# A change to a kernel

A Trainium2 kernel in raw Bass. Each change is traced through the code before it is run; then its result is given, and at the end why.

## The inputs

From the reference program:

~~~python
kernel_name = 'mk_macaron_d1_jaxref_r8_368061'
_drawn_inputs = setup_inputs
def setup_inputs(seed: int=0):
    np.random.seed(seed)
    _w = jnp.asarray
    def _L0_attn_setup():
        import jax, jax.numpy as jnp
        import numpy as np
        B, T, D = (8, 512, 128)
        def log_g(x):
            return jnp.where(x >= 0, jnp.log(jnp.maximum(x, 0) + 0.5), -jax.nn.softplus(-x))
        key = jax.random.key(seed)
        kx, kf, ki, kh = jax.random.split(key, 4)
        s = 1.0 / np.sqrt(D).astype(np.float32)
        return {'x': jax.random.normal(kx, (B, T, D), dtype=jnp.float32), 'Wf': jax.random.normal(kf, (D, D), dtype=jnp.float32) * s, 'Wi': jax.random.normal(ki, (D, D), dtype=jnp.float32) * s, 'Wh': jax.random.normal(kh, (D, D), dtype=jnp.float32) * s}
    _L0_attn_in = _L0_attn_setup()
    def _L0_ffn_setup():
        import jax, jax.numpy as jnp
        import numpy as np
        EPS = 1e-08
        def _ternary_linear(x, w):
            alpha = jnp.mean(jnp.abs(w))
            w_t = jnp.sign(w) * (jnp.abs(w) > 0.5 * alpha).astype(w.dtype)
            w_q = w + jax.lax.stop_gradient(w_t - w)
            d = x.shape[-1]
            rms = jnp.sqrt(jnp.sum(x * x, axis=-1, keepdims=True)) / jnp.sqrt(jnp.asarray(d, x.dtype))
            x_norm = x / (rms + EPS)
            return jnp.einsum('bsd,fd->bsf', x_norm, w_q)
        key = jax.random.key(seed)
        k1, k2, k3 = jax.random.split(key, 3)
        d_model, d_ff = (128, 512)
        B, S = (4, 512)
        x = jax.random.normal(k1, (B, S, d_model), dtype=jnp.float32)
        w_up = jax.random.normal(k2, (d_ff, d_model), dtype=jnp.float32) * 0.02
        w_down = jax.random.normal(k3, (d_model, d_ff), dtype=jnp.float32) * 0.02
        return {'x': x, 'w_up': w_up, 'w_down': w_down}
    _L0_ffn_in = _L0_ffn_setup()
    _d = {'L0_attn_x': _L0_attn_in['x'], 'L0_attn_Wf': _L0_attn_in['Wf'], 'L0_attn_Wi': _L0_attn_in['Wi'], 'L0_attn_Wh': _L0_attn_in['Wh'], 'L0_ffn_w_up': _L0_ffn_in['w_up'], 'L0_ffn_w_down': _L0_ffn_in['w_down']}
    _x0 = _d['L0_attn_x']
    _d['L0_attn_x'] = jax.random.normal(jax.random.fold_in(jax.random.key(seed), 1), (32, 256, 128), dtype=_x0.dtype)
    del _x0
    return _d
def setup_inputs(seed=0):
    import zlib
    import numpy as np
    out = dict(_drawn_inputs(seed))
    spreads = {}
    factors = {}
    for name, (base, spread) in spreads.items():
        noise = np.random.default_rng([zlib.crc32(name.encode()), seed]).standard_normal(out[name].shape)
        drawn = base * np.exp(spread * noise) if base else spread * noise
        out[name] = jnp.asarray(drawn.astype(out[name].dtype))
    for name, factor in factors.items():
        out[name] = (out[name] * factor).astype(out[name].dtype)
    return out
~~~

## The kernel

This version passes the check below.

~~~python
from contextlib import ExitStack
import concourse.bass as bass
from concourse import mybir
F32 = mybir.dt.float32
F16 = mybir.dt.float16
BF16 = mybir.dt.bfloat16
ALU = mybir.AluOpType
ACT = mybir.ActivationFunctionType
AXIS = mybir.AxisListType
P = 128
TILES = 4
GT = TILES * P
LN_EPS = 1e-5
RMS_EPS = 1e-8
H_SPLIT = 0.5
XN_SPLIT = 4096.0
POOL_TILES = 2
HALF = P // 2
OFF_DIAGONAL = -float(2 ** 60)
def build_macaron(nc, x_in, w_f, w_i, w_h, w_up, w_down, x_out):
    batch, seq, d = x_in.shape
    dff = w_up.shape[0]
    chunks = dff // P
    tiles = batch * seq // P
    groups = tiles // TILES
    assert d == P and chunks == 4 and GT % seq == 0 and groups % 2 == 0
    x_src = x_in.rearrange("b s d -> (b s) d").rearrange("(n p) d -> p n d", p=P)
    x_dst = x_out.rearrange("b s d -> (b s) d").rearrange("(n p) d -> p n d", p=P)
    with ExitStack() as ctx:
        def sb(name, shape, dt=F32):
            return ctx.enter_context(nc.sbuf_tensor(name, shape, dt))
        def sem(name):
            return ctx.enter_context(nc.semaphore(name))
        X = sb("X", [P, tiles, d])
        ident = sb("ident", [P, P])
        ident16 = sb("ident16", [P, P], BF16)
        off_diag = sb("off_diag", [P, TILES, HALF], BF16)
        ones = sb("ones", [P, P])
        half = sb("half", [P, 4 * TILES])
        minus_half = sb("minus_half", [P, TILES])
        up_raw = sb("up_raw", [P, chunks, d])
        down_raw = sb("down_raw", [P, dff])
        gate_raw = sb("gate_raw", [P, 3, d])
        below = sb("below", [P, dff])
        up_t = sb("up_t", [P, dff])
        down_t = sb("down_t", [P, dff])
        abs_sum = sb("abs_sum", [P, 2])
        limit = sb("limit", [P, 4])
        up_w = sb("up_w", [P, dff], F16)
        down_w = sb("down_w", [P, chunks, d], F16)
        down_w_half = sb("down_w_half", [P, chunks, d], F16)
        gate_w = sb("gate_w", [P, 3, d])
        st = sb("st", [P, 3, 2, TILES, 6])
        mv = [sb(f"mv{l}", [P, tiles, 3]) for l in range(3)]
        neg_mean = [sb(f"neg_mean{l}", [P, tiles]) for l in range(3)]
        shift = sb("shift", [P, tiles])
        rstd = [sb(f"rstd{l}", [P, tiles]) for l in range(3)]
        var_eps = sb("var_eps", [P, 2, TILES])
        root = [sb(f"root{l}", [P, 2, 2 * TILES, 2]) for l in range(3)]
        den = [sb(f"den{l}", [P, 2, 2 * TILES]) for l in range(3)]
        xn = sb("xn", [P, 2, TILES, d])
        xt_hi = sb("xt_hi", [P, 2, GT], F16)
        xt_lo = sb("xt_lo", [P, 2, GT], F16)
        h_hi = sb("h_hi", [P, 2, chunks, GT], F16)
        h_lo = sb("h_lo", [P, 2, chunks, GT], F16)
        square_junk = sb("square_junk", [P, 2, TILES, P], BF16)
        ssq = sb("ssq", [P, 2, TILES])
        rms = sb("rms", [P, 2, TILES])
        rms_den = sb("rms_den", [P, 4, TILES])
        y_scale = sb("y_scale", [P, 2, TILES])
        xt = sb("xt", [P, 2, GT])
        sig_h = sb("sig_h", [P, 2, GT])
        sig_i = sb("sig_i", [P, 2, GT])
        cand = sb("cand", [P, 2, GT])
        inject = sb("inject", [P, 2, GT])
        hidden = sb("hidden", [P, 2, GT])
        T = ctx.enter_context(nc.psum_tensor("T", [P, GT], F32))
        G = ctx.enter_context(nc.psum_tensor("G", [P, TILES, P], F32))
        U01 = ctx.enter_context(nc.psum_tensor("U01", [P, 2, GT], F32))
        U23 = ctx.enter_context(nc.psum_tensor("U23", [P, 2, GT], F32))
        Y = ctx.enter_context(nc.psum_tensor("Y", [P, 2, TILES, d], F32))
        U = [U01, U23]
        Z = [[U01[:, 0, :], U01[:, 1, :], U23[:, 0, :]],
             [U23[:, 1, :], Y[:, 0].rearrange("p t d -> p (t d)"), Y[:, 1].rearrange("p t d -> p (t d)")]]
        O = G
        x_loaded = [sem(f"x_loaded{g}") for g in range(groups)]
        x_stored = sem("x_stored")
        w_up_loaded, w_down_loaded, w_gate_loaded = sem("w_up_loaded"), sem("w_down_loaded"), sem("w_gate_loaded")
        consts_set, ident_zero = sem("consts_set"), sem("ident_zero")
        wsum_done, wtotal_done, limit_done = sem("wsum_done"), sem("wtotal_done"), sem("limit_done")
        mask_done = sem("mask_done")
        below_done, ternary_done = sem("below_done"), sem("ternary_done")
        w_turned, w_taken = sem("w_turned"), sem("w_taken")
        stats_done = [sem(f"stats_done{l}") for l in range(3)]
        mv_done = [sem(f"mv_done{l}") for l in range(3)]
        var_set = [sem(f"var_set{l}") for l in range(3)]
        root_done = [sem(f"root_done{l}") for l in range(3)]
        den_done = [sem(f"den_done{l}") for l in range(3)]
        rstd_done = [sem(f"rstd_done{l}") for l in range(3)]
        shift_done, xn_act_ready = sem("shift_done"), sem("xn_act_ready")
        xn_ready, xt_ready, xt_taken, hi_ready = sem("xn_ready"), sem("xt_ready"), sem("xt_taken"), sem("hi_ready")
        up_ready, gelu_done = sem("up_ready"), sem("gelu_done")
        h_hi_done, h_lo_done, w_halved = sem("h_hi_done"), sem("h_lo_done"), sem("w_halved")
        gram_done, ssq_done, rms_ready = sem("gram_done"), sem("ssq_done"), sem("rms_ready")
        rms_den_done, y_scale_done = sem("rms_den_done"), sem("y_scale_done")
        down_done, ffn_added = sem("down_done"), sem("ffn_added")
        gate_ready, sig_done, cand_done = sem("gate_ready"), sem("sig_done"), sem("cand_done")
        inject_done, scan_done = sem("inject_done"), sem("scan_done")
        turned_back, rnn_added = sem("turned_back"), sem("rnn_added")
        block = ctx.enter_context(nc.Block())
        def cols(g, n=TILES):
            return slice(g * TILES, g * TILES + n)
        def links(l):
            singles = 4 if l == 0 else groups
            return [(l, g, 1) for g in range(singles)] + [(l, g, 2) for g in range(singles, groups, 2)]
        def link_of(l, g):
            return next(i for i, (_, first, n) in enumerate(links(l)) if first <= g < first + n)
        def by_both(n):
            return groups + 2 <= n < 2 * groups
        def of_ffn(F):
            return F % groups
        @block.sync
        def _(sp):
            for g in range(groups):
                if g == 2:
                    sp.wait_ge(w_up_loaded, 16)
                    sp.wait_ge(w_down_loaded, 16)
                sp.dma_start(X[:, cols(g), :], x_src[:, cols(g), :]).then_inc(x_loaded[g], 16)
            for g in range(groups):
                sp.wait_ge(ffn_added, groups + g + 1)
                sp.dma_start(x_dst[:, cols(g), :], X[:, cols(g), :]).then_inc(x_stored, 16)
            sp.wait_ge(x_stored, 16 * groups)
        @block.gpsimd
        def _(pool):
            eng = nc.gpsimd
            eng.memset(ident[:], 0.0).then_inc(ident_zero, 1)
            eng.memset(ones[:], 1.0).then_inc(consts_set, 1)
            eng.memset(half[:], 0.5).then_inc(consts_set, 1)
            eng.memset(minus_half[:], -0.5).then_inc(consts_set, 1)
            pool.wait_ge(ident_zero, 1)
            eng.affine_select(out=ident[:], in_=ident[:], compare_op=ALU.not_equal, fill=1.0, base=0,
                              pattern=[[-1, P]], channel_multiplier=1).then_inc(consts_set, 1)
            def gram_constants():
                eng.memset(ident16[:], 0.0).then_inc(ident_zero, 1)
                eng.memset(off_diag[:], OFF_DIAGONAL).then_inc(ident_zero, 1)
                pool.wait_ge(ident_zero, 3)
                eng.affine_select(out=ident16[:], in_=ident16[:], compare_op=ALU.not_equal, fill=1.0, base=0,
                                  pattern=[[-1, P]], channel_multiplier=1).then_inc(consts_set, 1)
                for n in range(2):
                    eng.affine_select(out=off_diag[:], in_=off_diag[:], compare_op=ALU.not_equal, fill=0.0, base=-n * HALF,
                                      pattern=[[0, TILES], [-1, HALF]], channel_multiplier=1).then_inc(mask_done, 1)
                    pool.wait_ge(mask_done, n + 1)
            def ln_roots(i, l, first, n):
                w, par = n * TILES, i % 2
                pool.wait_ge(mv_done[l], i + 1)
                eng.tensor_scalar(mv[l][:, cols(first, w), 2], mv[l][:, cols(first, w), 1], RMS_EPS ** 2, LN_EPS * RMS_EPS ** 2,
                                  ALU.mult, ALU.add).then_inc(var_set[l], 1)
                eng.tensor_scalar(neg_mean[l][:, cols(first, w)], mv[l][:, cols(first, w), 0], -1.0, 1.0,
                                  ALU.mult, ALU.mult).then_inc(var_set[l], 1)
                pool.wait_ge(var_set[l], 2 * (i + 1))
                eng.tensor_tensor(root[l][:, par, 0:w, :], mv[l][:, cols(first, w), 1:3], half[:, 0:2 * w].rearrange("p (t e) -> p t e", e=2),
                                  ALU.pow).then_inc(root_done[l], 1)
                pool.wait_ge(root_done[l], i + 1)
                eng.tensor_tensor(den[l][:, par, 0:w], root[l][:, par, 0:w, 0], root[l][:, par, 0:w, 1],
                                  ALU.add).then_inc(den_done[l], 1)
            def rnn_scales(g):
                pool.wait_ge(var_set[1], 2 * (g + 1))
                eng.tensor_tensor(rstd[1][:, cols(g)], var_eps[:, g % 2, :], minus_half[:],
                                  ALU.pow).then_inc(rstd_done[1], 1)
                pool.wait_ge(rstd_done[1], g + 1)
                eng.tensor_tensor(shift[:, cols(g)], neg_mean[1][:, cols(g)], rstd[1][:, cols(g)],
                                  ALU.mult).then_inc(shift_done, 1)
            def norm(n):
                l, g = divmod(n, groups)
                pool.wait_ge(rstd_done[l], link_of(l, g) + 1)
                if n >= 2:
                    pool.wait_ge(xt_ready, n - 1)
                for t in range(POOL_TILES if by_both(n) else TILES):
                    c = g * TILES + t
                    m = eng.tensor_scalar(xn[:, n % 2, t, :], X[:, c, :], neg_mean[l][:, c:c + 1], rstd[l][:, c:c + 1],
                                          ALU.add, ALU.mult)
                m.then_inc(xn_ready, 1)
            def rms_step(F):
                par = F % 2
                pool.wait_ge(ssq_done, F + 1)
                eng.tensor_tensor(rms[:, par, :], ssq[:, par, :], half[:, 0:TILES], ALU.pow).then_inc(rms_ready, 1)
                pool.wait_ge(rms_ready, F + 1)
                eng.tensor_scalar(rms_den[:, F % 4, :], rms[:, par, :], 2.0 / dff ** 0.5, 2.0 * H_SPLIT * RMS_EPS,
                                  ALU.mult, ALU.add).then_inc(rms_den_done, 1)
            def inject_step(g):
                pool.wait_ge(cand_done, g + 1)
                pool.wait_ge(sig_done, 3 * g + 2)
                if g >= 2:
                    pool.wait_ge(scan_done, g - 1)
                eng.tensor_tensor(inject[:, g % 2, :], sig_i[:, g % 2, :], cand[:, g % 2, :], ALU.mult).then_inc(inject_done, 1)
            gram_constants()
            ln_roots(0, *links(0)[0])
            norm(0)
            ln_roots(1, *links(0)[1])
            norm(1)
            ln_roots(2, *links(0)[2])
            for s in range(0, 3 * groups):
                k, r, q = s, s - groups, s - 2 * groups
                if 0 <= k - 2 < groups:
                    rms_step(k - 2)
                if 0 <= q - 2 < groups:
                    rms_step(q - 2 + groups)
                if s + 2 < 3 * groups:
                    norm(s + 2)
                if 0 <= r < groups:
                    inject_step(r)
                if 0 <= s - 12 < groups:
                    rnn_scales(s - 12)
                if k == 0:
                    ln_roots(3, *links(0)[3])
                if k + 4 < groups and k % 2 == 1:
                    ln_roots(link_of(0, k + 3), *links(0)[link_of(0, k + 3)])
                if 0 <= s - 28 < groups:
                    ln_roots(link_of(2, s - 28), *links(2)[link_of(2, s - 28)])
            rms_step(2 * groups - 2)
            rms_step(2 * groups - 1)
        @block.scalar
        def _(act):
            eng = nc.scalar
            eng.dma_start(up_raw[:], w_up.rearrange("(c p) d -> p c d", p=P)).then_inc(w_up_loaded, 16)
            eng.dma_start(down_raw[:], w_down).then_inc(w_down_loaded, 16)
            for n, w in enumerate((w_h, w_i, w_f)):
                eng.dma_start(gate_raw[:, n, :], w).then_inc(w_gate_loaded, 16)
            act.preload_act_table(ACT.Gelu)
            def high_part(F):
                n = F if F < groups else F + groups
                act.wait_ge(xt_ready, n + 1)
                if F >= 2:
                    act.wait_ge(up_ready, 2 * F - 2)
                eng.mul(xt_hi[:, F % 2, :], T[:], XN_SPLIT).then_inc(hi_ready, 1)
            def rnn_moments(g):
                act.wait_ge(mv_done[1], g + 1)
                if g >= 2:
                    act.wait_ge(rstd_done[1], g - 1)
                eng.activation(var_eps[:, g % 2, :], mv[1][:, cols(g), 1], ACT.Copy, bias=LN_EPS).then_inc(var_set[1], 1)
                eng.mul(neg_mean[1][:, cols(g)], mv[1][:, cols(g), 0], -1.0).then_inc(var_set[1], 1)
            def norm_tile(n, t):
                g = n - groups
                act.wait_ge(shift_done, g + 1)
                act.wait_ge(xt_ready, n - 1)
                c = g * TILES + t
                eng.activation(xn[:, n % 2, t, :], X[:, c, :], ACT.Identity, bias=shift[:, c:c + 1],
                               scale=rstd[1][:, c:c + 1]).then_inc(xn_act_ready, 1)
            def gelu(F, part):
                act.wait_ge(up_ready, 2 * F + part + 1)
                eng.activation(U[part][:], U[part][:], ACT.Gelu, scale=1.0 / XN_SPLIT).then_inc(gelu_done, 1)
            def h_high(F, part):
                act.wait_ge(gelu_done, 2 * F + part + 1)
                if F >= 2:
                    act.wait_ge(down_done, F - 1)
                eng.mul(h_hi[:, F % 2, 2 * part:2 * part + 2, :], U[part][:], H_SPLIT).then_inc(h_hi_done, 1)
            def copy_turned(g):
                act.wait_ge(xt_ready, groups + g + 1)
                if g >= 2:
                    act.wait_ge(gate_ready, 3 * (g - 1))
                eng.copy(xt[:, g % 2, :], T[:]).then_inc(xt_taken, 1)
            def gate(g, n):
                act.wait_ge(gate_ready, 3 * g + n + 1)
                if n == 1 and g >= 2:
                    act.wait_ge(inject_done, g - 1)
                out = (sig_h[:, g % 2, :], sig_i[:, g % 2, :], Z[g % 2][2])[n]
                eng.activation(out, Z[g % 2][n], ACT.Sigmoid).then_inc(sig_done, 1)
            def turned(n):
                if groups <= n < 2 * groups:
                    copy_turned(n - groups)
                elif n < 3 * groups:
                    high_part(n if n < groups else n - groups)
            def sum_squares(F):
                act.wait_ge(gram_done, F + 1)
                if F >= 2:
                    act.wait_ge(rms_ready, F - 1)
                for t in range(TILES):
                    m = eng.activation(square_junk[:, F % 2, t, 0:HALF], G[:, t, 0:HALF], ACT.Relu, accum_out=ssq[:, F % 2, t:t + 1])
                m.then_inc(ssq_done, 1)
            def ffn(F, n_next):
                gelu(F, 0)
                turned(n_next)
                h_high(F, 0)
                gelu(F, 1)
                h_high(F, 1)
                if F not in (0, groups):
                    sum_squares(F - 1)
            act.wait_ge(w_turned, 1)
            eng.copy(up_w[:], Y[:, 0].rearrange("p t d -> p (t d)")).then_inc(w_taken, 1)
            high_part(0)
            act.wait_ge(w_turned, 2)
            eng.copy(gate_w[:], G[:, 0:3, :]).then_inc(w_taken, 1)
            for k in range(groups):
                if k == 1:
                    act.wait_ge(w_turned, 3)
                    eng.copy(down_w[:], Y[:, 1]).then_inc(w_taken, 1)
                ffn(k, k + 1)
                if k >= 11:
                    rnn_moments(k - 11)
            act.preload_act_table(ACT.Sigmoid)
            for r in range(groups):
                turned(groups + r + 1)
                if by_both(groups + r + 2):
                    norm_tile(groups + r + 2, 2)
                gate(r, 0)
                gate(r, 1)
                if by_both(groups + r + 2):
                    norm_tile(groups + r + 2, 3)
                gate(r, 2)
                if r == 0:
                    sum_squares(groups - 1)
                if r + 5 < groups:
                    rnn_moments(r + 5)
            act.preload_act_table(ACT.Gelu)
            for k in range(groups):
                ffn(groups + k, 2 * groups + k + 1)
            sum_squares(2 * groups - 1)
        @block.tensor
        def _(pe):
            pe.wait_ge(consts_set, 4)
            pe.wait_ge(wsum_done, 2)
            pe.matmul(G[:, 0, 0:2], ones[:], abs_sum[:], start=True, stop=True).then_inc(wtotal_done, 1)
            pe.wait_ge(ternary_done, 1)
            for c in range(chunks):
                m = pe.transpose(Y[:, 0, c, :], up_t[:, c * P:(c + 1) * P], ident[:])
            m.then_inc(w_turned, 1)
            def turn(n):
                pe.wait_ge(xn_ready, n + 1)
                if by_both(n):
                    pe.wait_ge(xn_act_ready, 2 * (n - groups - 1))
                if n >= 1:
                    pe.wait_ge(xt_taken, n)
                for t in range(TILES):
                    m = pe.transpose(T[:, t * P:(t + 1) * P], xn[:, n % 2, t, :], ident[:])
                m.then_inc(xt_ready, 1)
            def up(F, part):
                n = F if F < groups else F + groups
                if part == 0:
                    pe.wait_ge(xt_taken, n + 1)
                if F == 0:
                    pe.wait_ge(w_taken, 1)
                elif F == groups:
                    pe.wait_ge(sig_done, 3 * groups - 4 + 2 * part)
                    pe.wait_ge(cand_done, groups - 1 + part)
                    if part == 1:
                        pe.wait_ge(scan_done, groups - 1)
                else:
                    pe.wait_ge(h_lo_done, 2 * F + part - 1)
                for c in range(2):
                    f0 = (2 * part + c) * P
                    pe.matmul(U[part][:, c, :], up_w[:, f0:f0 + P], xt_hi[:, F % 2, :], start=True, stop=False)
                    m = pe.matmul(U[part][:, c, :], up_w[:, f0:f0 + P], xt_lo[:, F % 2, :], start=False, stop=True)
                m.then_inc(up_ready, 1)
            def gram(F):
                par = F % 2
                pe.wait_ge(h_lo_done, 2 * F + 2)
                if F == 0:
                    pe.wait_ge(consts_set, 5)
                    pe.wait_ge(mask_done, 2)
                    pe.wait_ge(w_taken, 2)
                elif F == groups:
                    pe.wait_ge(rnn_added, groups)
                if F >= 1:
                    pe.wait_ge(ssq_done, F)
                for n in range(2):
                    pe.matmul(G[n * HALF:(n + 1) * HALF, :, 0:HALF], ident16[:, n * HALF:(n + 1) * HALF], off_diag[:],
                              start=True, stop=False, tile_position=(0, n * HALF))
                for t in range(TILES):
                    for c in range(chunks):
                        last = t == TILES - 1 and c == chunks - 1
                        for right in (h_hi, h_lo):
                            for n in range(2):
                                i = slice(t * P + n * HALF, t * P + (n + 1) * HALF)
                                m = pe.matmul(G[n * HALF:(n + 1) * HALF, t, 0:HALF], h_hi[:, par, c, i], right[:, par, c, i],
                                              start=False, stop=last and right is h_lo, tile_position=(0, n * HALF))
                m.then_inc(gram_done, 1)
            def down(F):
                par = F % 2
                if F == 0:
                    pe.wait_ge(w_halved, 1)
                if F >= 2:
                    pe.wait_ge(ffn_added, F - 1)
                for t in range(TILES):
                    for c in range(chunks):
                        for part, w in ((h_hi, down_w), (h_lo, down_w_half)):
                            m = pe.matmul(Y[:, par, t, :], part[:, par, c, t * P:(t + 1) * P], w[:, c, :],
                                          start=(c == 0 and part is h_hi), stop=(c == chunks - 1 and part is h_lo))
                m.then_inc(down_done, 1)
            def gates(g):
                pe.wait_ge(xt_taken, groups + g + 1)
                if g >= 2:
                    pe.wait_ge(cand_done, g - 1)
                    pe.wait_ge(sig_done, 3 * (g - 1))
                    pe.wait_ge(scan_done, g - 1)
                elif g == 0:
                    pe.wait_ge(h_lo_done, 2 * groups)
                for n in range(3):
                    if g == 1 and n >= 1:
                        pe.wait_ge(ffn_added, groups - 2 + n)
                    pe.matmul(Z[g % 2][n], gate_w[:, n, :], xt[:, g % 2, :], start=True, stop=True).then_inc(gate_ready, 1)
            def turn_back(g):
                pe.wait_ge(scan_done, g + 1)
                if g == 0:
                    pe.wait_ge(ssq_done, groups)
                else:
                    pe.wait_ge(rnn_added, g)
                for t in range(TILES):
                    m = pe.transpose(O[:, t, :], hidden[:, g % 2, t * P:(t + 1) * P], ident[:])
                m.then_inc(turned_back, 1)
            turn(0)
            pe.wait_ge(w_gate_loaded, 48)
            pe.wait_ge(limit_done, 1)
            for n in range(3):
                m = pe.transpose(G[:, n, :], gate_raw[:, n, :], ident[:])
            m.then_inc(w_turned, 1)
            up(0, 0)
            turn(1)
            up(0, 1)
            pe.wait_ge(ternary_done, 2)
            for c in range(chunks):
                m = pe.transpose(Y[:, 1, c, :], down_t[:, c * P:(c + 1) * P], ident[:])
            m.then_inc(w_turned, 1)
            for k in range(1, groups):
                up(k, 0)
                turn(k + 1)
                up(k, 1)
                gram(k - 1)
                down(k - 1)
            for r in range(groups):
                turn(groups + r + 1)
                gates(r)
                if r >= 1:
                    turn_back(r - 1)
                if r == 0:
                    gram(groups - 1)
                    down(groups - 1)
            up(groups, 0)
            turn(2 * groups + 1)
            up(groups, 1)
            turn_back(groups - 1)
            for k in range(1, groups):
                up(groups + k, 0)
                if k + 1 < groups:
                    turn(2 * groups + k + 1)
                up(groups + k, 1)
                gram(groups + k - 1)
                down(groups + k - 1)
            gram(2 * groups - 1)
            down(2 * groups - 1)
        @block.vector
        def _(dve):
            vec = nc.vector
            def weight_sum(n):
                dve.wait_ge((w_up_loaded, w_down_loaded)[n], 16)
                vec.tensor_reduce(abs_sum[:, n:n + 1], down_raw[:] if n else up_raw[:].rearrange("p c d -> p (c d)"),
                                  AXIS.X, ALU.add, apply_absolute_value=True).then_inc(wsum_done, 1)
            def weight_limits():
                dve.wait_ge(wtotal_done, 1)
                for n in range(2):
                    for sign in range(2):
                        m = vec.tensor_scalar(limit[:, 2 * n + sign:2 * n + sign + 1], G[:, 0, n:n + 1],
                                              (0.5 if sign == 0 else -0.5) / (dff * d), None, ALU.mult)
                m.then_inc(limit_done, 1)
                dve.wait_ge(limit_done, 1)
            def ternary_below(n, raw):
                if n:
                    dve.wait_ge(ternary_done, n)
                vec.tensor_scalar(below[:], raw, limit[:, 2 * n + 1:2 * n + 2], None, ALU.is_lt).then_inc(below_done, 1)
            def ternary(n, raw, out):
                dve.wait_ge(below_done, n + 1)
                vec.scalar_tensor_tensor(out=out[:], in0=raw, scalar=limit[:, 2 * n:2 * n + 1], in1=below[:],
                                         op0=ALU.is_gt, op1=ALU.subtract).then_inc(ternary_done, 1)
            def stats(l, g):
                dve.wait_ge(x_loaded[g], 16)
                for t in range(TILES):
                    m = vec.bn_stats(st[:, l, g % 2, t, :], X[:, g * TILES + t, :])
                m.then_inc(stats_done[l], 1)
            def mean_var(l, g):
                dve.wait_ge(stats_done[l], g + 1)
                for t in range(TILES):
                    m = vec.bn_aggr(mv[l][:, g * TILES + t, 0:2], st[:, l, g % 2, t, :])
                _, first, n = links(l)[link_of(l, g)]
                if g == first + n - 1:
                    m.then_inc(mv_done[l], 1)
            def scales(i, l, first, n):
                dve.wait_ge(den_done[l], i + 1)
                vec.reciprocal(rstd[l][:, cols(first, n * TILES)], den[l][:, i % 2, 0:n * TILES]).then_inc(rstd_done[l], 1)
            def low_part(F):
                dve.wait_ge(hi_ready, F + 1)
                vec.scalar_tensor_tensor(out=xt_lo[:, F % 2, :], in0=T[:], scalar=XN_SPLIT, in1=xt_hi[:, F % 2, :],
                                         op0=ALU.mult, op1=ALU.subtract).then_inc(xt_taken, 1)
            def h_low(F, part):
                dve.wait_ge(h_hi_done, 2 * F + part + 1)
                vec.scalar_tensor_tensor(out=h_lo[:, F % 2, 2 * part:2 * part + 2, :], in0=h_hi[:, F % 2, 2 * part:2 * part + 2, :],
                                         scalar=-1.0 / H_SPLIT, in1=U[part][:], op0=ALU.mult, op1=ALU.add).then_inc(h_lo_done, 1)
            def halve_down():
                dve.wait_ge(w_taken, 3)
                vec.tensor_scalar(down_w_half[:], down_w[:], H_SPLIT, None, ALU.mult).then_inc(w_halved, 1)
            def scale_y(F):
                dve.wait_ge(rms_den_done, F + 1)
                vec.reciprocal(y_scale[:, F % 2, :], rms_den[:, F % 4, :]).then_inc(y_scale_done, 1)
            def add_ffn(F):
                dve.wait_ge(y_scale_done, F + 1)
                dve.wait_ge(down_done, F + 1)
                for t in range(TILES):
                    xt_ = X[:, of_ffn(F) * TILES + t, :]
                    m = vec.scalar_tensor_tensor(out=xt_, in0=Y[:, F % 2, t, :], scalar=y_scale[:, F % 2, t:t + 1], in1=xt_,
                                                 op0=ALU.mult, op1=ALU.add)
                m.then_inc(ffn_added, 1)
            def candidate(g):
                dve.wait_ge(sig_done, 3 * g + 1)
                if g >= 2:
                    dve.wait_ge(inject_done, g - 1)
                vec.scalar_tensor_tensor(out=cand[:, g % 2, :], in0=Z[g % 2][0], scalar=0.5, in1=sig_h[:, g % 2, :],
                                         op0=ALU.add, op1=ALU.max).then_inc(cand_done, 1)
            def scan(g):
                dve.wait_ge(inject_done, g + 1)
                dve.wait_ge(sig_done, 3 * g + 3)
                if g >= 2:
                    dve.wait_ge(turned_back, g - 1)
                for b in range(GT // seq):
                    part = slice(b * seq, (b + 1) * seq)
                    m = vec.tensor_tensor_scan(hidden[:, g % 2, part], Z[g % 2][2][:, part], inject[:, g % 2, part],
                                               0.5, ALU.mult, ALU.add)
                m.then_inc(scan_done, 1)
            def add_rnn(g):
                dve.wait_ge(turned_back, g + 1)
                vec.tensor_tensor(X[:, cols(g), :], O[:], X[:, cols(g), :], ALU.add).then_inc(rnn_added, 1)
            later = [(l, g, t) for l in (1, 2) for g in range(groups) for t in range(TILES)]
            def later_stats(s):
                room = 0 if s < groups - 9 else 1 if s < groups - 5 else 4
                for _ in range(min(room, len(later))):
                    l, g, t = later.pop(0)
                    if t == 0:
                        dve.wait_ge(ffn_added if l == 1 else rnn_added, g + 1)
                    m = vec.bn_stats(st[:, l, g % 2, t, :], X[:, g * TILES + t, :])
                    if t == TILES - 1:
                        m.then_inc(stats_done[l], 1)
                        mean_var(l, g)
            def finish_ffn(k, q):
                for j, E in ((k - 2, k - 2), (q - 2, groups + q - 2)):
                    if 0 <= j < groups:
                        scale_y(E)
                        add_ffn(E)
            stats(0, 0)
            mean_var(0, 0)
            weight_sum(0)
            weight_sum(1)
            weight_limits()
            ternary_below(0, up_raw[:].rearrange("p c d -> p (c d)"))
            scales(0, *links(0)[0])
            ternary(0, up_raw[:].rearrange("p c d -> p (c d)"), up_t)
            stats(0, 1)
            mean_var(0, 1)
            stats(0, 2)
            mean_var(0, 2)
            low_part(0)
            scales(1, *links(0)[1])
            ternary_below(1, down_raw[:])
            ternary(1, down_raw[:], down_t)
            stats(0, 3)
            mean_var(0, 3)
            scales(2, *links(0)[2])
            for s in range(0, 3 * groups + 2):
                k, r, q = s, s - groups, s - 2 * groups
                F = k if k < groups else groups + q
                in_ffn = 0 <= k < groups or 0 <= q < groups
                if k + 4 < groups:
                    stats(0, k + 4)
                    mean_var(0, k + 4)
                if k + 3 < groups and k >= 2 and k % 2 == 0:
                    scales(link_of(0, k + 2), *links(0)[link_of(0, k + 2)])
                if s > 2 * groups and 0 <= s - 29 < groups:
                    scales(s - 29, *links(2)[s - 29])
                if 0 <= r - 1 < groups:
                    scan(r - 1)
                if not in_ffn:
                    finish_ffn(k, q)
                if 0 <= r < groups:
                    candidate(r)
                if 29 <= s <= 2 * groups:
                    scales(s - 29, *links(2)[s - 29])
                if r == groups - 1:
                    low_part(groups)
                if in_ffn:
                    if F + 1 not in (groups, 2 * groups):
                        low_part(F + 1)
                    if F == 1:
                        halve_down()
                    h_low(F, 0)
                    h_low(F, 1)
                    finish_ffn(k, q)
                later_stats(s)
                if 0 <= r - 1 < groups:
                    add_rnn(r - 1)
                if k == 0:
                    scales(3, *links(0)[3])
def kernel(**inputs):
    import numpy as np
    import concourse.bacc as bacc
    from concourse.bass_utils import run_bass_kernel_spmd as run
    names = ["L0_attn_x", "L0_attn_Wf", "L0_attn_Wi", "L0_attn_Wh", "L0_ffn_w_up", "L0_ffn_w_down"]
    nc = bacc.Bacc("TRN2", target_bir_lowering=False, num_devices=1)
    arrays, args = {}, []
    for name in names:
        a = np.ascontiguousarray(inputs[name])
        arrays[f"in_{name}"] = a
        args.append(nc.dram_tensor(f"in_{name}", a.shape, mybir.dt.from_np(a.dtype), kind="ExternalInput").ap())
    out = nc.dram_tensor("out_x", arrays["in_L0_attn_x"].shape, F32, kind="ExternalOutput").ap()
    build_macaron(nc, *args, out)
    return run(nc, [arrays], core_ids=[0]).results[0]["out_x"]
~~~

## The check

Each version is built for the chip and then run in the instruction-level simulator with its race detector on. The run must end, and the outputs must be finite and agree with the reference within bounds. A version can fail by a data race, a semaphore race, a deadlock, NaN or inf, wrong values, a read of memory that it has not written, or a refusal by the build. The simulator fills memory that was never written with NaN and refuses most reads of bytes that still belong to an earlier tile.

## Change 1, to the kernel above

~~~diff
--- before.py
+++ after.py
@@ -42,8 +42,7 @@
         down_raw = sb("down_raw", [P, dff])
         gate_raw = sb("gate_raw", [P, 3, d])
         below = sb("below", [P, dff])
-        up_t = sb("up_t", [P, dff])
-        down_t = sb("down_t", [P, dff])
+        abs_junk = sb("abs_junk", [P, 2, dff])
         abs_sum = sb("abs_sum", [P, 2])
         limit = sb("limit", [P, 4])
         up_w = sb("up_w", [P, dff], F16)
@@ -83,6 +82,7 @@
         Z = [[U01[:, 0, :], U01[:, 1, :], U23[:, 0, :]],
              [U23[:, 1, :], Y[:, 0].rearrange("p t d -> p (t d)"), Y[:, 1].rearrange("p t d -> p (t d)")]]
         O = G
+        total = [G[:, 0, 0:1], U23[:, 1, 0:1]]
         x_loaded = [sem(f"x_loaded{g}") for g in range(groups)]
         x_stored = sem("x_stored")
         w_up_loaded, w_down_loaded, w_gate_loaded = sem("w_up_loaded"), sem("w_down_loaded"), sem("w_gate_loaded")
@@ -90,7 +90,8 @@
         wsum_done, wtotal_done, limit_done = sem("wsum_done"), sem("wtotal_done"), sem("limit_done")
         mask_done = sem("mask_done")
         below_done, ternary_done = sem("below_done"), sem("ternary_done")
-        w_turned, w_taken = sem("w_turned"), sem("w_taken")
+        w_turned, gate_taken = sem("w_turned"), sem("gate_taken")
+        var_first, den_first, xn_first = sem("var_first"), sem("den_first"), sem("xn_first")
         stats_done = [sem(f"stats_done{l}") for l in range(3)]
         mv_done = [sem(f"mv_done{l}") for l in range(3)]
         var_set = [sem(f"var_set{l}") for l in range(3)]
@@ -122,10 +123,13 @@
         @block.sync
         def _(sp):
             for g in range(groups):
-                if g == 2:
-                    sp.wait_ge(w_up_loaded, 16)
-                    sp.wait_ge(w_down_loaded, 16)
                 sp.dma_start(X[:, cols(g), :], x_src[:, cols(g), :]).then_inc(x_loaded[g], 16)
+                if g == 0:
+                    sp.dma_start(up_raw[:], w_up.rearrange("(c p) d -> p c d", p=P)).then_inc(w_up_loaded, 16)
+                if g == 1:
+                    sp.dma_start(down_raw[:], w_down).then_inc(w_down_loaded, 16)
+                    for n, w in enumerate((w_h, w_i, w_f)):
+                        sp.dma_start(gate_raw[:, n, :], w).then_inc(w_gate_loaded, 16)
             for g in range(groups):
                 sp.wait_ge(ffn_added, groups + g + 1)
                 sp.dma_start(x_dst[:, cols(g), :], X[:, cols(g), :]).then_inc(x_stored, 16)
@@ -157,12 +161,16 @@
                                   ALU.mult, ALU.add).then_inc(var_set[l], 1)
                 eng.tensor_scalar(neg_mean[l][:, cols(first, w)], mv[l][:, cols(first, w), 0], -1.0, 1.0,
                                   ALU.mult, ALU.mult).then_inc(var_set[l], 1)
-                pool.wait_ge(var_set[l], 2 * (i + 1))
+                pool.wait_ge(var_set[l], 2 * (i if l == 0 else i + 1))
                 eng.tensor_tensor(root[l][:, par, 0:w, :], mv[l][:, cols(first, w), 1:3], half[:, 0:2 * w].rearrange("p (t e) -> p t e", e=2),
                                   ALU.pow).then_inc(root_done[l], 1)
                 pool.wait_ge(root_done[l], i + 1)
                 eng.tensor_tensor(den[l][:, par, 0:w], root[l][:, par, 0:w, 0], root[l][:, par, 0:w, 1],
                                   ALU.add).then_inc(den_done[l], 1)
+            def first_roots():
+                pool.wait_ge(var_first, 1)
+                eng.tensor_tensor(root[0][:, 0, 0:TILES, :], mv[0][:, cols(0), 1:3], half[:, 0:2 * TILES].rearrange("p (t e) -> p t e", e=2),
+                                  ALU.pow).then_inc(root_done[0], 1)
             def rnn_scales(g):
                 pool.wait_ge(var_set[1], 2 * (g + 1))
                 eng.tensor_tensor(rstd[1][:, cols(g)], var_eps[:, g % 2, :], minus_half[:],
@@ -194,8 +202,7 @@
                     pool.wait_ge(scan_done, g - 1)
                 eng.tensor_tensor(inject[:, g % 2, :], sig_i[:, g % 2, :], cand[:, g % 2, :], ALU.mult).then_inc(inject_done, 1)
             gram_constants()
-            ln_roots(0, *links(0)[0])
-            norm(0)
+            first_roots()
             ln_roots(1, *links(0)[1])
             norm(1)
             ln_roots(2, *links(0)[2])
@@ -222,11 +229,11 @@
         @block.scalar
         def _(act):
             eng = nc.scalar
-            eng.dma_start(up_raw[:], w_up.rearrange("(c p) d -> p c d", p=P)).then_inc(w_up_loaded, 16)
-            eng.dma_start(down_raw[:], w_down).then_inc(w_down_loaded, 16)
-            for n, w in enumerate((w_h, w_i, w_f)):
-                eng.dma_start(gate_raw[:, n, :], w).then_inc(w_gate_loaded, 16)
             act.preload_act_table(ACT.Gelu)
+            def weight_sum(n):
+                act.wait_ge((w_up_loaded, w_down_loaded)[n], 16)
+                eng.activation(abs_junk[:, n, :], down_raw[:] if n else up_raw[:].rearrange("p c d -> p (c d)"), ACT.Abs,
+                               accum_out=abs_sum[:, n:n + 1]).then_inc(wsum_done, 1)
             def high_part(F):
                 n = F if F < groups else F + groups
                 act.wait_ge(xt_ready, n + 1)
@@ -279,21 +286,21 @@
                 m.then_inc(ssq_done, 1)
             def ffn(F, n_next):
                 gelu(F, 0)
-                turned(n_next)
+                if F > 0:
+                    turned(n_next)
                 h_high(F, 0)
                 gelu(F, 1)
+                if F == 0:
+                    turned(n_next)
                 h_high(F, 1)
                 if F not in (0, groups):
                     sum_squares(F - 1)
-            act.wait_ge(w_turned, 1)
-            eng.copy(up_w[:], Y[:, 0].rearrange("p t d -> p (t d)")).then_inc(w_taken, 1)
+            weight_sum(0)
+            weight_sum(1)
             high_part(0)
-            act.wait_ge(w_turned, 2)
-            eng.copy(gate_w[:], G[:, 0:3, :]).then_inc(w_taken, 1)
+            act.wait_ge(w_turned, 3)
+            eng.copy(gate_w[:], G[:, 0:3, :]).then_inc(gate_taken, 1)
             for k in range(groups):
-                if k == 1:
-                    act.wait_ge(w_turned, 3)
-                    eng.copy(down_w[:], Y[:, 1]).then_inc(w_taken, 1)
                 ffn(k, k + 1)
                 if k >= 11:
                     rnn_moments(k - 11)
@@ -317,19 +324,19 @@
             sum_squares(2 * groups - 1)
         @block.tensor
         def _(pe):
-            pe.wait_ge(consts_set, 4)
-            pe.wait_ge(wsum_done, 2)
-            pe.matmul(G[:, 0, 0:2], ones[:], abs_sum[:], start=True, stop=True).then_inc(wtotal_done, 1)
-            pe.wait_ge(ternary_done, 1)
-            for c in range(chunks):
-                m = pe.transpose(Y[:, 0, c, :], up_t[:, c * P:(c + 1) * P], ident[:])
-            m.then_inc(w_turned, 1)
+            def weight_total(n):
+                pe.wait_ge(wsum_done, n + 1)
+                pe.matmul(total[n], ones[:], abs_sum[:, n:n + 1], start=True, stop=True).then_inc(wtotal_done, 1)
+            def turn_first():
+                for t in range(TILES):
+                    pe.wait_ge(xn_first, t + 1)
+                    m = pe.transpose(T[:, t * P:(t + 1) * P], xn[:, 0, t, :], ident[:])
+                m.then_inc(xt_ready, 1)
             def turn(n):
-                pe.wait_ge(xn_ready, n + 1)
+                pe.wait_ge(xn_ready, n)
                 if by_both(n):
                     pe.wait_ge(xn_act_ready, 2 * (n - groups - 1))
-                if n >= 1:
-                    pe.wait_ge(xt_taken, n)
+                pe.wait_ge(xt_taken, n)
                 for t in range(TILES):
                     m = pe.transpose(T[:, t * P:(t + 1) * P], xn[:, n % 2, t, :], ident[:])
                 m.then_inc(xt_ready, 1)
@@ -338,7 +345,7 @@
                 if part == 0:
                     pe.wait_ge(xt_taken, n + 1)
                 if F == 0:
-                    pe.wait_ge(w_taken, 1)
+                    pe.wait_ge(ternary_done, 1)
                 elif F == groups:
                     pe.wait_ge(sig_done, 3 * groups - 4 + 2 * part)
                     pe.wait_ge(cand_done, groups - 1 + part)
@@ -357,7 +364,7 @@
                 if F == 0:
                     pe.wait_ge(consts_set, 5)
                     pe.wait_ge(mask_done, 2)
-                    pe.wait_ge(w_taken, 2)
+                    pe.wait_ge(gate_taken, 1)
                 elif F == groups:
                     pe.wait_ge(rnn_added, groups)
                 if F >= 1:
@@ -407,19 +414,26 @@
                 for t in range(TILES):
                     m = pe.transpose(O[:, t, :], hidden[:, g % 2, t * P:(t + 1) * P], ident[:])
                 m.then_inc(turned_back, 1)
-            turn(0)
+            pe.wait_ge(consts_set, 4)
+            pe.wait_ge(w_up_loaded, 16)
+            for c in range(chunks):
+                m = pe.transpose(Y[:, 0, c, :], up_raw[:, c, :], ident[:])
+            m.then_inc(w_turned, 1)
+            weight_total(0)
+            pe.wait_ge(w_down_loaded, 16)
+            for c in range(chunks):
+                m = pe.transpose(Y[:, 1, c, :], down_raw[:, c * P:(c + 1) * P], ident[:])
+            m.then_inc(w_turned, 1)
+            weight_total(1)
+            turn_first()
             pe.wait_ge(w_gate_loaded, 48)
-            pe.wait_ge(limit_done, 1)
+            pe.wait_ge(limit_done, 2)
             for n in range(3):
                 m = pe.transpose(G[:, n, :], gate_raw[:, n, :], ident[:])
             m.then_inc(w_turned, 1)
             up(0, 0)
+            up(0, 1)
             turn(1)
-            up(0, 1)
-            pe.wait_ge(ternary_done, 2)
-            for c in range(chunks):
-                m = pe.transpose(Y[:, 1, c, :], down_t[:, c * P:(c + 1) * P], ident[:])
-            m.then_inc(w_turned, 1)
             for k in range(1, groups):
                 up(k, 0)
                 turn(k + 1)
@@ -450,26 +464,24 @@
         @block.vector
         def _(dve):
             vec = nc.vector
-            def weight_sum(n):
-                dve.wait_ge((w_up_loaded, w_down_loaded)[n], 16)
-                vec.tensor_reduce(abs_sum[:, n:n + 1], down_raw[:] if n else up_raw[:].rearrange("p c d -> p (c d)"),
-                                  AXIS.X, ALU.add, apply_absolute_value=True).then_inc(wsum_done, 1)
-            def weight_limits():
-                dve.wait_ge(wtotal_done, 1)
-                for n in range(2):
-                    for sign in range(2):
-                        m = vec.tensor_scalar(limit[:, 2 * n + sign:2 * n + sign + 1], G[:, 0, n:n + 1],
-                                              (0.5 if sign == 0 else -0.5) / (dff * d), None, ALU.mult)
+            def weight_limits(n):
+                dve.wait_ge(wtotal_done, n + 1)
+                for sign in range(2):
+                    m = vec.tensor_scalar(limit[:, 2 * n + sign:2 * n + sign + 1], total[n],
+                                          (0.5 if sign == 0 else -0.5) / (dff * d), None, ALU.mult)
                 m.then_inc(limit_done, 1)
-                dve.wait_ge(limit_done, 1)
-            def ternary_below(n, raw):
+            def ternary_below(n):
+                dve.wait_ge(w_turned, n + 1)
+                dve.wait_ge(limit_done, n + 1)
                 if n:
                     dve.wait_ge(ternary_done, n)
-                vec.tensor_scalar(below[:], raw, limit[:, 2 * n + 1:2 * n + 2], None, ALU.is_lt).then_inc(below_done, 1)
-            def ternary(n, raw, out):
+                vec.tensor_scalar(below[:], Y[:, n].rearrange("p t d -> p (t d)"), limit[:, 2 * n + 1:2 * n + 2], None,
+                                  ALU.is_lt).then_inc(below_done, 1)
+            def ternary(n):
                 dve.wait_ge(below_done, n + 1)
-                vec.scalar_tensor_tensor(out=out[:], in0=raw, scalar=limit[:, 2 * n:2 * n + 1], in1=below[:],
-                                         op0=ALU.is_gt, op1=ALU.subtract).then_inc(ternary_done, 1)
+                out = down_w[:].rearrange("p c d -> p (c d)") if n else up_w[:]
+                vec.scalar_tensor_tensor(out=out, in0=Y[:, n].rearrange("p t d -> p (t d)"), scalar=limit[:, 2 * n:2 * n + 1],
+                                         in1=below[:], op0=ALU.is_gt, op1=ALU.subtract).then_inc(ternary_done, 1)
             def stats(l, g):
                 dve.wait_ge(x_loaded[g], 16)
                 for t in range(TILES):
@@ -483,8 +495,22 @@
                 if g == first + n - 1:
                     m.then_inc(mv_done[l], 1)
             def scales(i, l, first, n):
-                dve.wait_ge(den_done[l], i + 1)
+                dve.wait_ge(den_done[l], i if l == 0 else i + 1)
                 vec.reciprocal(rstd[l][:, cols(first, n * TILES)], den[l][:, i % 2, 0:n * TILES]).then_inc(rstd_done[l], 1)
+            def first_variances():
+                dve.wait_ge(mv_done[0], 1)
+                vec.tensor_scalar(mv[0][:, cols(0), 2], mv[0][:, cols(0), 1], RMS_EPS ** 2, LN_EPS * RMS_EPS ** 2,
+                                  ALU.mult, ALU.add).then_inc(var_first, 1)
+            def first_norm():
+                dve.wait_ge(root_done[0], 1)
+                vec.tensor_tensor(den[0][:, 0, 0:TILES], root[0][:, 0, 0:TILES, 0], root[0][:, 0, 0:TILES, 1],
+                                  ALU.add).then_inc(den_first, 1)
+                dve.wait_ge(den_first, 1)
+                vec.reciprocal(rstd[0][:, cols(0)], den[0][:, 0, 0:TILES]).then_inc(rstd_done[0], 1)
+                dve.wait_ge(rstd_done[0], 1)
+                for t in range(TILES):
+                    vec.tensor_scalar(xn[:, 0, t, :], X[:, t, :], mv[0][:, t, 0:1], rstd[0][:, t:t + 1],
+                                      ALU.subtract, ALU.mult).then_inc(xn_first, 1)
             def low_part(F):
                 dve.wait_ge(hi_ready, F + 1)
                 vec.scalar_tensor_tensor(out=xt_lo[:, F % 2, :], in0=T[:], scalar=XN_SPLIT, in1=xt_hi[:, F % 2, :],
@@ -494,7 +520,7 @@
                 vec.scalar_tensor_tensor(out=h_lo[:, F % 2, 2 * part:2 * part + 2, :], in0=h_hi[:, F % 2, 2 * part:2 * part + 2, :],
                                          scalar=-1.0 / H_SPLIT, in1=U[part][:], op0=ALU.mult, op1=ALU.add).then_inc(h_lo_done, 1)
             def halve_down():
-                dve.wait_ge(w_taken, 3)
+                dve.wait_ge(ternary_done, 2)
                 vec.tensor_scalar(down_w_half[:], down_w[:], H_SPLIT, None, ALU.mult).then_inc(w_halved, 1)
             def scale_y(F):
                 dve.wait_ge(rms_den_done, F + 1)
@@ -544,27 +570,31 @@
                         add_ffn(E)
             stats(0, 0)
             mean_var(0, 0)
-            weight_sum(0)
-            weight_sum(1)
-            weight_limits()
-            ternary_below(0, up_raw[:].rearrange("p c d -> p (c d)"))
-            scales(0, *links(0)[0])
-            ternary(0, up_raw[:].rearrange("p c d -> p (c d)"), up_t)
+            first_variances()
             stats(0, 1)
             mean_var(0, 1)
+            weight_limits(0)
+            weight_limits(1)
+            first_norm()
+            ternary_below(0)
+            ternary(0)
+            low_part(0)
+            scales(1, *links(0)[1])
+            ternary_below(1)
+            ternary(1)
+            halve_down()
             stats(0, 2)
             mean_var(0, 2)
-            low_part(0)
-            scales(1, *links(0)[1])
-            ternary_below(1, down_raw[:])
-            ternary(1, down_raw[:], down_t)
             stats(0, 3)
             mean_var(0, 3)
-            scales(2, *links(0)[2])
             for s in range(0, 3 * groups + 2):
                 k, r, q = s, s - groups, s - 2 * groups
                 F = k if k < groups else groups + q
                 in_ffn = 0 <= k < groups or 0 <= q < groups
+                if k == 0:
+                    h_low(0, 0)
+                    scales(2, *links(0)[2])
+                    low_part(1)
                 if k + 4 < groups:
                     stats(0, k + 4)
                     mean_var(0, k + 4)
@@ -583,11 +613,10 @@
                 if r == groups - 1:
                     low_part(groups)
                 if in_ffn:
-                    if F + 1 not in (groups, 2 * groups):
+                    if F + 1 not in (1, groups, 2 * groups):
                         low_part(F + 1)
-                    if F == 1:
-                        halve_down()
-                    h_low(F, 0)
+                    if F > 0:
+                        h_low(F, 0)
                     h_low(F, 1)
                     finish_ffn(k, q)
                 later_stats(s)
~~~

### Trace

1. The diff in order, with groups=16, tiles=64.
 - SBUF: `up_t` and `down_t` go, `abs_junk` comes. `total` aliases G column 0 and U23's second bank.
 - Semaphores: `w_taken` goes; `gate_taken`, `var_first`, `den_first`, `xn_first` come.
 - SP issues the weight loads after X groups 0 and 1.
 - Pool: `first_roots` replaces `ln_roots(0)` and `norm(0)`; `var_set[0]` counts drop by one link.
 - ACT: computes the weight sums by Abs with `accum_out`; loses the `up_w` and `down_w` copies; reorders `ffn(0)`.
 - PE: transposes raw weights into Y, runs one total per weight, has `turn_first`; `turn` waits `xn_ready>=n`; `up(0,1)` precedes `turn(1)`.
 - DVE: limits per weight, ternary from Y, `first_variances`, `first_norm`, a new prologue order, and h_low(0,0), scales(2), low_part(1) at the top of k==0.

2. Space and names. 2×2048 B leave and 4096 B come, so there is no growth. Every old `w_taken` wait (up, gram, halve_down) is replaced, and no use of `up_t`, `down_t` or `norm(0)` remains.

3. Loads. `up_raw`'s readers are ACT (`w_up_loaded` 16) and PE (same); `down_raw` likewise on `w_down_loaded`. `gate_raw` has three DMAs on one semaphore, and PE waits 48, the full total, which partial completions cannot fake.

4. Totals. ACT writes `abs_sum` column 0, then column 1, each raising `wsum_done`; PE waits 1 and then 2. `ones` and `ident` come under `consts_set` 4. Is the G matmul's result overwritten before DVE reads it? PE next writes G only after `pe.wait_ge(limit_done, 2)`, and both limit blocks precede that count. `total[1]` lies in U23's second bank; the next writer, `up(0,1)`, follows the same wait on PE. The Trainium skill forbids two engines in one bank and quadrant at once (PSUM page); these waits separate them.

5. Ternary. `up_raw[:, c, :]` holds rows c*128+p, so its transpose in Y[:,0,c,:] is [d, f], the `up_w` layout. `down_raw` chunk c turns to [f, d], the `down_w[:, c, :]` layout. Thresholding after the transpose commutes with it. DVE waits `w_turned` n+1 and `limit_done` n+1, then `below_done`; `below` is reused for n=1 after `ternary_done` 1. One PSUM input (Y), SBUF `below` and an SBUF scalar, all at partition 0, with output to SBUF F16, are legal. Meanwhile PE may write Y[:,1] while Y[:,0] is read: these are different 2 KiB banks.

6. When is Y rewritten? `down(0)` waits `w_halved` 1, which follows `ternary_done` 2, so both Y reads and both weight writes are complete. `up(0,0)` waits `ternary_done` 1 for `up_w`. `down_w` itself reaches PE through the same `w_halved`.

7. First norm. `bn_aggr` raises `mv_done[0]` to 1; DVE waits it, writes column 2 and raises `var_first`. Pool reads columns 1:3 after that, so the aggregation is ordered too. `half` was set by Pool before `gram_constants`, whose later `mask_done` 2 Pool waits for; its memset precedes those in the queue and is elementwise on the same partitions and cores. DVE then waits `root_done` 1, `den_first` 1 and `rstd_done` 1 in turn, so each same-engine read-after-write has a semaphore, as the Trainium skill's Vector page demands. The subtract-then-multiply form equals adding the negated mean; `neg_mean[0]` columns 0..3 are now neither written nor read.

8. Does Pool overwrite root[0] slot 0 while DVE reads it? `ln_roots(2)` is the next writer, par 0. Between them stands `norm(1)`, which waits `rstd_done[0]` 2, raised by `scales(1)` after `first_norm`. The read of `root` finished before `den_first`, and the read of `den` before `rstd_done` 1, so both slots are free.

9. Shifted counts. For l=0, i=1: `var_set` reaches 2 and the wait is 2; `root_done` reaches 2, wait 2; `den_done` reaches 1, and `scales(1)` waits 1. For i=3: 6, 4 and 3 against waits of 6, 4 and 3. Last i=9: 18, 10 and 9. For l=2 the first link still has its own increments, and the old expressions apply.

10. The xn path. `turn_first` waits `xn_first` 1 to 4 and raises `xt_ready` to 1. `norm(1)` raises `xn_ready` to 1; `turn(1)` waits 1. At n=18 the count after `norm(18)` is 18; at 47 it is 47. `norm(2)` rewrites xn slot 0 after `xt_ready` 1, so after the DVE writes and the PE reads.

11. Could the startup order deadlock? DVE reaches `weight_limits(1)`, needing PE transposes and ACT sums, neither of which needs later DVE work. `first_norm` needs only Pool's `first_roots`. `low_part(0)` needs `hi_ready` 1, from ACT after `turn_first`. `scales(1)` needs `ln_roots(1)`, whose `mv_done` 2 was issued early. PE's G transposes need `limit_done` 2, already given.

12. Trip k=0. PE runs up(0,0), up(0,1), turn(1); the last needs `xn_ready` 1 and `xt_taken` 1. ACT does gelu(0,0), h_high(0,0), gelu(0,1), high_part(1), h_high(0,1). DVE does h_low(0,0) on `h_hi_done` 1, scales(2) on `den_done` 2 (mv_done 3 was given before the loop), low_part(1) on `hi_ready` 2, then h_low(0,1). `scales(3)` needs `ln_roots(3)` after `norm(2)`, which has `rstd_done` 3 and `xt_ready` 1. Nothing circles. T is rewritten by `turn(1)` after low_part(0), itself after ACT's read.

13. Later trips. `up(1,0)` waits `xt_taken` 2 and `h_lo_done` 1; `F + 1 not in (1, ...)` skips only the moved low_part(1), and `F > 0` skips only the moved h_low(0,0). At s=16..31 F falls to 0..15 again, but `in_ffn` is false there. At F=16 `turned` keeps its old place. `gram(0)` waits `gate_taken` 1 before writing G, and this also covers PE's later read of `gate_w`.

14. Values. Abs accumulated on ACT instead of DVE changes alpha only by rounding; a weight that close to the threshold is unlikely, and one flip among 65536 would be minor. Abs is a cheap function present in every table set, by the Trainium skill's ScalarE page.

15. Forecast: no fault was found. The riskiest new access is Pool's rewrite of root[0] and den[0] slot 0 after DVE took over their reading; `pool.wait_ge(rstd_done[l], link_of(l, g) + 1)` in `norm(1)` closes it. A pass is expected.

Verdict before the run: it passes the check (chance of passing: 88 in 100).

### Result

The version passed the check. It also gave the right result on a Trainium2 chip.

## Why change 1 passed

A near version failed with a data race:

~~~text
PsumBankConflict: PSUM bank conflict (core 0): PE WRITE(G) and the earlier DVE READ(G) both use PSUM bank 1, partitions 0-31, and nothing orders them: the earlier instruction is DVE instruction #19 and engine PE is only synchronized with DVE instructions through #0.
Prior Instruction I-5869 : DVE TensorScalarPtr out=[dt.float32@limit_set+1:[[4, 128], [1, 1]]] in=[dt.float32@G_set:[[512, 128], [1, 1]], -0.00000762939453125] op0=AluOpType.mult reverse0=False op1=AluOpType.bypass reverse1=False apply_transpose=False is_tensor_scalar_addr=False is_scalar_tensor_tensor=False is_tensor_tensor_scan=False negate_second_output=False  update:S[limit_done]++1
[cut]
~~~

From that version to this one:

~~~diff
--- before.py
+++ after.py
@@ -83,4 +83,5 @@
              [U23[:, 1, :], Y[:, 0].rearrange("p t d -> p (t d)"), Y[:, 1].rearrange("p t d -> p (t d)")]]
         O = G
+        total = [G[:, 0, 0:1], U23[:, 1, 0:1]]
         x_loaded = [sem(f"x_loaded{g}") for g in range(groups)]
         x_stored = sem("x_stored")
@@ -90,5 +91,6 @@
         mask_done = sem("mask_done")
         below_done, ternary_done = sem("below_done"), sem("ternary_done")
-        w_turned, gate_taken, xn_first = sem("w_turned"), sem("gate_taken"), sem("xn_first")
+        w_turned, gate_taken = sem("w_turned"), sem("gate_taken")
+        var_first, den_first, xn_first = sem("var_first"), sem("den_first"), sem("xn_first")
         stats_done = [sem(f"stats_done{l}") for l in range(3)]
         mv_done = [sem(f"mv_done{l}") for l in range(3)]
@@ -160,5 +162,5 @@
                 eng.tensor_scalar(neg_mean[l][:, cols(first, w)], mv[l][:, cols(first, w), 0], -1.0, 1.0,
                                   ALU.mult, ALU.mult).then_inc(var_set[l], 1)
-                pool.wait_ge(var_set[l], 2 * i + 1 if l == 0 else 2 * (i + 1))
+                pool.wait_ge(var_set[l], 2 * (i if l == 0 else i + 1))
                 eng.tensor_tensor(root[l][:, par, 0:w, :], mv[l][:, cols(first, w), 1:3], half[:, 0:2 * w].rearrange("p (t e) -> p t e", e=2),
                                   ALU.pow).then_inc(root_done[l], 1)
@@ -167,5 +169,5 @@
                                   ALU.add).then_inc(den_done[l], 1)
             def first_roots():
-                pool.wait_ge(var_set[0], 1)
+                pool.wait_ge(var_first, 1)
                 eng.tensor_tensor(root[0][:, 0, 0:TILES, :], mv[0][:, cols(0), 1:3], half[:, 0:2 * TILES].rearrange("p (t e) -> p t e", e=2),
                                   ALU.pow).then_inc(root_done[0], 1)
@@ -325,5 +327,5 @@
             def weight_total(n):
                 pe.wait_ge(wsum_done, n + 1)
-                pe.matmul(G[:, 0, n:n + 1], ones[:], abs_sum[:, n:n + 1], start=True, stop=True).then_inc(wtotal_done, 1)
+                pe.matmul(total[n], ones[:], abs_sum[:, n:n + 1], start=True, stop=True).then_inc(wtotal_done, 1)
             def turn_first():
                 for t in range(TILES):
@@ -466,5 +468,5 @@
                 dve.wait_ge(wtotal_done, n + 1)
                 for sign in range(2):
-                    m = vec.tensor_scalar(limit[:, 2 * n + sign:2 * n + sign + 1], G[:, 0, n:n + 1],
+                    m = vec.tensor_scalar(limit[:, 2 * n + sign:2 * n + sign + 1], total[n],
                                           (0.5 if sign == 0 else -0.5) / (dff * d), None, ALU.mult)
                 m.then_inc(limit_done, 1)
@@ -494,15 +496,16 @@
                     m.then_inc(mv_done[l], 1)
             def scales(i, l, first, n):
-                dve.wait_ge(den_done[l], i + 1)
+                dve.wait_ge(den_done[l], i if l == 0 else i + 1)
                 vec.reciprocal(rstd[l][:, cols(first, n * TILES)], den[l][:, i % 2, 0:n * TILES]).then_inc(rstd_done[l], 1)
             def first_variances():
                 dve.wait_ge(mv_done[0], 1)
                 vec.tensor_scalar(mv[0][:, cols(0), 2], mv[0][:, cols(0), 1], RMS_EPS ** 2, LN_EPS * RMS_EPS ** 2,
-                                  ALU.mult, ALU.add).then_inc(var_set[0], 1)
+                                  ALU.mult, ALU.add).then_inc(var_first, 1)
             def first_norm():
                 dve.wait_ge(root_done[0], 1)
                 vec.tensor_tensor(den[0][:, 0, 0:TILES], root[0][:, 0, 0:TILES, 0], root[0][:, 0, 0:TILES, 1],
-                                  ALU.add).then_inc(den_done[0], 1)
-                scales(0, *links(0)[0])
+                                  ALU.add).then_inc(den_first, 1)
+                dve.wait_ge(den_first, 1)
+                vec.reciprocal(rstd[0][:, cols(0)], den[0][:, 0, 0:TILES]).then_inc(rstd_done[0], 1)
                 dve.wait_ge(rstd_done[0], 1)
                 for t in range(TILES):
~~~

The near version broke in bank G while the two weight totals are formed. In the near version both totals went to G: `pe.matmul(G[:, 0, n:n + 1], ...)`. The second matmul waits only `wsum_done`, which ACT raises, so nothing kept it behind DVE's read of column 0 in `weight_limits(0)`. The message shows this: PE WRITE(G) against a DVE read of G that writes `limit_set+1`, scale -0.00000762939453125 (-0.5/65536), the second sign of n=0, with PE synchronized with DVE only through #0. Different columns do not help: the message objects to the shared bank 1, and the Trainium skill's PSUM page says guard by bank and quadrant, not address.

Here `total = [G[:, 0, 0:1], U23[:, 1, 0:1]]` sends the second total to another bank. PE's next writes to these two banks, the gate transposes into G and later `up(0,1)` into U23, follow `pe.wait_ge(limit_done, 2)`, after both limit reads. In the kernel before the change, one matmul wrote both columns and PE waited `ternary_done` and `limit_done` before touching G again.

The near version also let DVE and Pool raise `var_set[0]` and `den_done[0]`; this one uses `var_first` and `den_first`, so each count has one engine behind it. The printed part of its message does not report those semaphores.

The trace in hindsight. The forecast was right. Step 4 decided it: it names the bank rule, the two banks and `limit_done` 2. Its sentence on G asks about the "next" PE write and gets the gate transposes, which is right only because `total[1]` is in U23; the trace did not say that this split is the protection. Step 15 called Pool's rewrite of root[0] and den[0] the riskiest access; the near version's run failed at G instead, though the ordering given in step 8 holds. Step 12 says "mv_done 3 was given before the loop"; `stats(0, 3)`/`mean_var(0, 3)` make it 4 there, and 3 suffices for scales(2). The result settles the start order and the shifted counts of steps 9 to 12. Step 14 left the ACT sum's rounding as a likelihood; simulator and chip values both came out right. Two side remarks are false, without bearing on the forecast. Step 5 says that PE may write Y[:,1] while Y[:,0] is read; it cannot, because `weight_limits(1)` waits `wtotal_done` 2, which follows those transposes on PE, and DVE runs it before `ternary_below(0)`. Step 15 says that DVE took over the reading of root[0] and den[0]; that holds for root[0] only, since `scales(0)` already read den[0] on DVE, and what is new there is that DVE also writes it.

To carry over. When one PSUM result is split into two matmuls whose readers run in between, check that the second matmul either waits for the first result's reader or writes another bank or quadrant; separate columns of one bank and quadrant are not enough.
